# A change to a kernel

A Trainium2 kernel in raw Bass. Each change is traced through the code before it is run; then its result is given, and at the end why.

## The inputs

From the reference program:

~~~python
kernel_name = 'mk_decoder_postln_d1_seqx_r8_4365b9'
~~~

The reference program's inputs, by name, type and shape:

~~~text
x: float32 [8, 128, 128]
ctx_1024: float32 [8, 77, 128]
L0_attn_w_qkv: float32 [128, 3072]
L0_attn_w_conv: float32 [16, 1, 13, 1]
L0_attn_w_fc: float32 [1024, 128]
L0_attn_b_fc: float32 [128]
L0_ffn_gate_w: float32 [128, 8]
L0_ffn_w1: float32 [8, 128, 512]
L0_ffn_b1: float32 [8, 512]
L0_ffn_w2: float32 [8, 512, 128]
L0_ffn_b2: float32 [8, 128]
~~~

## The kernel

This version passes the check below. Parts that the changes do not touch are left out, as marked.

~~~python
from contextlib import ExitStack
import concourse.bass as bass
from concourse import mybir
F32 = mybir.dt.float32
U32 = mybir.dt.uint32
ALU = mybir.AluOpType
ACT = mybir.ActivationFunctionType
AX_X = mybir.AxisListType.X
P = 128
B, N, D = 8, 128, 128
H, DH = 16, 64
M = 32
L = N // M
ITERS = 6
K = 13
S = 77
E, F = 8, 512
FK = F // P
PAIRS = H // 2
HG = H // 4
GROUPS = B * HG
CH = 4
GC = GROUPS // CH
NB = B * N // P + E - 1
EPS = 1e-5
BANK = 512
QKL_BANKS = (6, 7, 0, 1, 4, 5, 6, 7)
WT_BANKS = (4, 5, 0, 1, 6, 7)
GG_VECTOR = (5, 7, 9, 11, 13, 15)
U_VECTOR = (0, 2)
U_SCALAR = (1, 3, 4, 5, 6, 7)
GG_SCALAR = tuple(h for h in range(H) if h not in GG_VECTOR)
ROW = D + 2
NS = 3
LOADS = ((0, 2), (2, 6), (6, NB))
HB = B // 2
DE = D + E
EARLY = 4
XA_BANK = (6, 4)
def cubic_factors():
    r = 4.0
    for _ in range(60):
        r -= (((r - 7) * r + 15) * r - 13) / ((3 * r - 14) * r + 15)
    return r, r - 7, 13 / r
ROOT, QB, QA = cubic_factors()
def program(nc, x, ctx_in, w_qkv, w_conv, w_fc, b_fc, gate_w, w1, b1, w2, b2, out):
    ctx = ExitStack()
    with ctx:
        def sb(name, shape, dtype=F32):
            return ctx.enter_context(nc.sbuf_tensor(name, shape, dtype))
        def sem(name):
            return ctx.enter_context(nc.semaphore(name))
        banks = ctx.enter_context(nc.psum_tensor("banks", [P, 8, BANK], F32))
        bank = [banks[:, i, :] for i in range(8)]
# ... lines 55 to 60 left out
        WT = sb("WT", [P, 3, PAIRS, D])
        wfc = sb("wfc", [P, PAIRS, D])
        NV = sb("NV", [P, H, D])
        qkl = sb("qkl", [P, PAIRS, 2, B * M])
        GG = sb("GG", [P, B, 2, H, M])
# ... lines 66 to 68 left out
        YT = sb("YT", [P, 2, BANK])
        A2 = sb("A2", [P, GROUPS, M])
        A2T = sb("A2T", [P, GROUPS, M])
        V = sb("V", [P, GROUPS, 2, M])
        MM = sb("MM", [P, GROUPS, 2, M])
        GB = sb("GB", [P, GROUPS, M])
# ... lines 75 to 86 left out
        before = sb("before", [P, P])
# ... lines 88 to 100 left out
        CC = gg_flat[:, 0:4096].rearrange("p (b h m) -> p b h m", b=B, h=H)
        U = gg_flat[:, 4096:8192].rearrange("p (b g d) -> p b g d", b=B, g=HG)
        CT = A1[:].rearrange("p b h m -> p (b h m)").rearrange("p (b g n) -> p b g n", b=B, g=HG)
        xTr = GB[:].rearrange("p g m -> p (g m)").rearrange("p (b n) -> p b n", b=B)
        R = E3
# ... lines 106 to 112 left out
        gwc = res[:, D:DE]
        x2e = MM[:].rearrange("p g w m -> p (g w m)")[:, 0:B * ROW].rearrange("p (b c) -> p b c", b=B)
        x2 = x2e[:, :, 0:D]
        b2s = A1[:].rearrange("p b h m -> p (b h m)")[:, 0:E * D].rearrange("p (e d) -> p e d", e=E)
# ... lines 117 to 126 left out
        Q = WT[:].rearrange("p w a d -> p (w a d)")[:, 0:GROUPS * M].rearrange("p (g m) -> p g m", g=GROUPS)
# ... lines 128 to 153 left out
        CT_mm, CT_even, CT_odd = sem("CT_mm"), sem("CT_even"), sem("CT_odd")
        PV_mm, MQ_ready, QM_mm, V_ready = sem("PV_mm"), sem("MQ_ready"), sem("QM_mm"), sem("V_ready")
        U_mm, U_vector, U_scalar = sem("U_mm"), sem("U_vector"), sem("U_scalar")
        attn_mm, var_ready, std_ready, x1_ready = sem("attn_mm"), sem("var_ready"), sem("std_ready"), sem("x1_ready")
# ... lines 158 to 176 left out
        padded = nc.dram_tensor("padded_taps", (H, 2 * P - 1), F32)
        xs_dram = nc.dram_tensor("sorted_tokens", (NB * P, ROW), F32)
        toeplitz = bass.AP(padded, 0, [[1, P], [2 * P - 1, H], [1, N]])
        cols = {}
        at = 0
# ... lines 182 to 193 left out
        def stat(name, lo=0, n=None):
            a, k = cols[name]
            return st[:, a + lo:a + lo + (k if n is None else n)]
        steps = ITERS * CH
        def expert_numbers(engine, lo, hi):
            _, values = nc.values_load_multi_w_load_instructions(expert_u[0:1, lo:hi], engines=[engine], min_val=0,
                                                                 max_val=E - 1)
            return list(values)
        def xa(n):
            return banks[:, XA_BANK[n]:XA_BANK[n] + 2, 0:2 * DE].rearrange("p k (b c) -> p k b c", b=2)
        def xa_of(b):
            return xa(b // HB)[:, b % HB // 2, b % 2, :]
        def slot_rows(t):
            return t.ap().rearrange("(j p) c -> p j c", p=P)
        def GG_stored(h):
            if h in GG_VECTOR:
                return GG_vector, GG_VECTOR.index(h) + 1
            return GG_scalar, GG_SCALAR.index(h) + 1
        def quad(q):
            return slice(M * q, M * (q + 1))
        block = ctx.enter_context(nc.Block())
        @block.sync
# ... lines 216 to 242 left out
        def _(pool):
# ... lines 244 to 275 left out
            for q in range(4):
                eye = ident[quad(q), quad(q)]
                nc.gpsimd.tensor_scalar(eye_a[quad(q), :], eye, QA, None, ALU.mult).then_inc(const_ready, 1)
            pool.wait_ge(const_ready, 1 + E + 4)
            nc.gpsimd.tensor_copy(res[:, 0:D], ident[:]).then_inc(res_ready, 1)
# ... lines 281 to 290 left out
            for b in range(B):
# ... lines 292 to 295 left out
                nc.gpsimd.tensor_tensor(A1[:, b], A1[:, b], stat("rs1", H * b, H).unsqueeze(2)
                                        .broadcast_to([P, H, M]), ALU.mult).then_inc(A1_ready, 1)
            pool.wait_ge(QM_mm, steps)
            nc.gpsimd.memset(xs, 0.0).then_inc(xs_zero, 1)
            pool.wait_ge(counting_ready, 1)
# ... lines 301 to 312 left out
            def deviation(n):
                lo = HB * (n % 2)
                pool.wait_ge(var_ready, n + 1)
                nc.gpsimd.tensor_tensor(stat("rstd", lo, HB), stat("sd", lo, HB), stat("mhalf").broadcast_to([P, HB]),
                                        ALU.pow).then_inc(std_ready, 1)
            def sort_rows(n, lo, hi):
                pool.wait_ge(x2_ready, hi)
                pool.wait_ge(weight_ready, n + 1)
                pool.wait_ge(slot_ready, n + 1)
                for b in range(lo, hi):
                    nc.gpsimd.indirect_dma_start(out=xs_dram.ap(),
                                                 out_offset=bass.IndirectOffsetOnAxis(slot_u[:, b:b + 1], 0),
                                                 in_=x2e[:, b, :], in_offset=None).then_inc(xs_sent, 16)
# ... lines 326 to 328 left out
            pool.wait_ge(number_ready, B)
            sort_rows(0, 0, HB // 2)
            deviation(3)
            sort_rows(0, HB // 2, HB)
            sort_rows(1, HB, B)
            def slot_deviation(j):
                pool.wait_ge(slot_var, j + 1)
                nc.gpsimd.tensor_tensor(stat("rstd", j, 1), stat("sd", j, 1), stat("mhalf"), ALU.pow
                                        ).then_inc(slot_rstd, 1)
            slot_deviation(0)
            for j in range(NB):
                if j + 1 < NB:
                    slot_deviation(j + 1)
                pool.wait_ge(number_ready, B + 1 + sum(j >= lo for lo, _ in LOADS[1:]))
                pool.wait_ge(ys_ready, j + 1)
                nc.gpsimd.indirect_dma_start(out=out.rearrange("b n d -> (b n) d"),
                                             out_offset=bass.IndirectOffsetOnAxis(number_u[:, j:j + 1], 0),
                                             in_=ys[:, j, :], in_offset=None, bounds_check=B * N - 1,
                                             oob_is_err=False).then_inc(rows_sent, 16)
        @block.tensor
        def _(pe):
            mm, tr = nc.tensor.matmul, nc.tensor.transpose
            pe.wait_ge(ident_ready, 1)
            pe.wait_ge(in_x, 16)
            for b in range(B):
                i = tr(bank[b // 4][:, P * (b % 4):P * (b % 4 + 1)], x_sb[:, b, :], ident[:])
                if b % 4 == 3:
                    i.then_inc(xT_mm, 1)
            def weights_transposed(pairs):
                for m in pairs:
                    n = m // 4
                    i = tr(bank[WT_BANKS[n]][:, P * (m % 4):P * (m % 4) + P], wqkv[:, P * m:P * m + P], ident[:])
                if m % 4 == 3:
                    i.then_inc(WT_mm, 1)
            pe.wait_ge(in_wq, 16)
            weights_transposed(range(0, 4))
            weights_transposed(range(4, 8))
            pe.wait_ge(xl_ready, 2)
            pe.wait_ge(in_wk, 16)
            def landmarks(p):
                if p == 2:
                    pe.wait_ge(xT_ready, 2)
                if p == 4:
                    pe.wait_ge(WT_ready, 2)
                if p >= 6:
                    pe.wait_ge(qkl_even if p % 2 == 0 else qkl_odd, 1)
                for w in range(2):
                    i = mm(bank[QKL_BANKS[p]][:, 256 * w:256 * w + 256], wqkv[:, 1024 * w + P * p:1024 * w + P * p + P],
                           xl, start=True, stop=True)
                i.then_inc(qkl_mm, 1)
            def sim2(hg):
                pe.wait_ge(qkl_even, hg + 1)
                pe.wait_ge(qkl_odd, hg + 1)
                for b in range(B):
                    for h in range(4 * hg, 4 * hg + 4):
                        k = slice(DH * (h % 2), DH * (h % 2) + DH)
                        c = ((b % 4) * HG + hg) * M
                        i = mm(bank[2 + b // 4][quad(h % 4), c:c + M], qkl[k, h // 2, 0, M * b:M * b + M],
                               qkl[k, h // 2, 1, M * b:M * b + M], start=True, stop=True)
                    if hg == HG - 1 and b % 4 == 3:
                        i.then_inc(sim2_mm, 1)
            for p in range(PAIRS):
                landmarks(p)
                if p in (3, 5, 7):
                    sim2((p - 3) // 2)
            pe.wait_ge(qkl_even, 2)
            pe.wait_ge(qkl_odd, 2)
            weights_transposed(range(8, 12))
            weights_transposed(range(12, 16))
            sim2(HG - 1)
            pe.wait_ge(in_wv, 16)
            weights_transposed(range(16, 20))
            weights_transposed(range(20, 24))
            pe.wait_ge(WT_ready, 4)
            for h in range(H):
                if h in (2, 3):
                    pe.wait_ge(WT_ready, h + 3)
                if h in (6, 7):
                    pe.wait_ge(sim2_shift, h - 5)
                if h >= 8:
                    pe.wait_ge(*GG_stored(h - 8))
                k = slice(DH * (h % 2), DH * (h % 2) + DH)
                mm(bank[(4 + h) % 8][:, 0:256], WT[k, 0, h // 2, :], qkl[k, h // 2, 1, :], start=True, stop=True)
                mm(bank[(4 + h) % 8][:, 256:512], WT[k, 1, h // 2, :], qkl[k, h // 2, 0, :],
                   start=True, stop=True).then_inc(GG_mm, 1)
            def peaks():
                pe.wait_ge(peak_ready, 1)
                for w in range(2):
                    i = tr(bank[3][0:1, P * w:P * w + P], stat("peak", w, 1), ident[:])
                i.then_inc(peak_mm, 1)
            def scale():
                pe.wait_ge(const_ready, 1)
                pe.wait_ge(cinv_ready, 1)
                mm(bank[3][:, 256:257], ones[:], stat("cinv")[0:1, :], start=True, stop=True).then_inc(c_mm, 1)
            def head_values(n, first, second):
                for p in range(4 * n, 4 * n + 4):
                    for w in range(2):
                        k = slice(DH * w, DH * w + DH)
                        c = P * (p % 4)
                        i = mm(bank[second if w else first][:, c:c + P], WT[k, 2, p, :], wfc[k, p, :],
                               start=True, stop=True)
                i.then_inc(NV_mm, 1)
            def first_contexts():
                for b in range(4):
                    i = tr(bank[0][:, S * b:S * b + S], ctxn[:, b, :], ident[0:S, 0:S])
                i.then_inc(ctxT_mm, 1)
            def small_transposes():
                for b in range(4, B):
                    tr(bank[7][:, S * (b % 4):S * (b % 4) + S], ctxn[:, b, :], ident[0:S, 0:S])
                tr(bank[7][:, 4 * S:4 * S + E * FK], b1n, ident[0:E * FK, 0:E * FK])
                pe.wait_ge(route_const, 3 + 8 + NB + E)
                pe.wait_ge(in_gate, 16)
                mm(bank[7][:, BANK - P - E:BANK - P], ones_pp[:], gw[:], start=True, stop=True)
                mm(bank[7][:, BANK - P:BANK], ones_pp[:], before[:], start=True, stop=True).then_inc(ctxT_mm, 1)
            def squares(n):
                for g in range(16 * n, 16 * n + 16):
                    for q in range(4):
                        t = A2T[quad(q), g, :]
                        i = mm(bank[3 + n][quad(q), M * (g % 16):M * (g % 16) + M], t, t, start=True, stop=True)
                i.then_inc(P0_mm, 1)
            pe.wait_ge(in_wfc, 16)
            pe.wait_ge(*GG_stored(8))
            pe.wait_ge(*GG_stored(11))
            head_values(0, 4, 7)
            pe.wait_ge(in_ctx, 16)
            pe.wait_ge(*GG_stored(12))
            first_contexts()
            pe.wait_ge(GG_scalar, len(GG_SCALAR))
            pe.wait_ge(GG_vector, len(GG_VECTOR))
            pe.wait_ge(xTr_ready, 1)
            for s in range(B + 5):
                if s < B:
                    if s >= 2:
                        pe.wait_ge(sim1_shift, s - 1)
                    mm(bank[1 + s % 2][:], xTr[:, s, :], GG[:, s, 0].rearrange("p h m -> p (h m)"),
                       start=True, stop=True).then_inc(sim1_mm, 1)
                    if s == 0:
                        peaks()
                    if s >= 2:
                        pe.wait_ge(exp3_done, HG * (s - 1))
                    for g in range(HG):
                        i = mm(bank[5 + s % 2][:, N * g:N * g + N], GG[:, s, 1, 4 * g:4 * g + 4].rearrange("p h m -> p (h m)"),
                               xT[:, N * s:N * s + N], start=True, stop=True)
                    i.then_inc(sim3_mm, 1)
                if s == 0:
                    scale()
                    pe.wait_ge(NV_ready, 1)
                    pe.wait_ge(in_b1, 16)
                    small_transposes()
                if s == 1:
                    pe.wait_ge(A2T_ready, 1)
                    pe.wait_ge(c_ready, 1)
                    squares(0)
                if s == 2:
                    pe.wait_ge(ctxT_ready, 1)
                    head_values(1, 0, 4)
                if s == 3:
                    pe.wait_ge(NV_ready, 2)
                    squares(1)
                    pe.wait_ge(b1T_ready, 1)
                if 3 <= s < B + 3:
                    b = s - 3
                    pe.wait_ge(attn3_ready, b + 1)
                    if b >= 1:
                        pe.wait_ge(E3T_ready, b)
                    for g in range(HG):
                        i = tr(bank[7][:, P * g:P * g + P], E3[:, b, g, :], ident[:])
                    i.then_inc(E3T_mm, 1)
                if 4 <= s < B + 4:
                    b = s - 4
                    pe.wait_ge(E3T_ready, b + 1)
                    if b >= 1:
                        pe.wait_ge(YT_ready, b)
                    mm(bank[0][:], x_sb[:, b, :], E3T[:, b % 2, :], start=True, stop=True).then_inc(YT_mm, 1)
                if s >= 5:
                    b = s - 5
                    pe.wait_ge(YT_ready, b + 1)
                    if b < 2:
                        pe.wait_ge(V_ready, 2 * (b + 1))
                    if b >= 2:
                        pe.wait_ge(R_ready, b - 1)
                    for h in range(H):
                        i = mm(bank[3 + b % 2][quad(h % 4), P * (h // 4):P * (h // 4) + P],
                               YT[:, b % 2, M * h:M * h + M], NV[:, h, :], start=True, stop=True)
                    i.then_inc(R_mm, 1)
            def convolution(first):
                for p in range(first, first + 4):
                    if p >= 4:
                        pe.wait_ge(C_even if p % 2 == 0 else C_odd, (p - 4) // 2 + 1)
                    for w in range(2):
                        i = mm(bank[4 + p % 4][:, 256 * w:256 * w + 256], Tt[:, 2 * p + w, :], A1[:, :, 2 * p + w, :],
                               start=True, stop=True)
                    i.then_inc(C_mm, 1)
            pe.wait_ge(W0_ready, 2)
            pe.wait_ge(YT_ready, B)
            pe.wait_ge(sim1_shift, B)
            pe.wait_ge(exp3_done, HG * B)
            pe.wait_ge(R_ready, B - 1)
            pe.wait_ge(in_T, 16)
            pe.wait_ge(A1_ready, B)
            def first_product(c):
                for g in range(GC * c, GC * c + GC):
                    for q in range(4):
                        i = mm(bank[c % 2][quad(q), 64 * (g % GC):64 * (g % GC) + 64], V[quad(q), g, 0, :],
                               V[quad(q), g], start=True, stop=True)
                i.then_inc(PV_mm, 1)
            def second_product(c, last):
                for g in range(GC * c, GC * c + GC):
                    for q in range(4):
                        i = mm(bank[2 + c % 2][quad(q), 64 * (g % GC) + M * last:64 * (g % GC) + 64],
                               Q[quad(q), g, :], MM[quad(q), g, 1 if last else 0:2, :], start=True, stop=True)
                i.then_inc(QM_mm, 1)
            first_product(0)
            first_product(1)
            with pe.Fori(1, ITERS) as r:
                for n in range(CH):
                    pe.wait_ge(V_ready, CH * r + (n - 1))
                    pe.wait_ge(MQ_ready, 2).then_inc(MQ_ready, -2)
                    first_product((n + 2) % CH)
                    second_product(n, False)
            for n in range(CH):
                k = steps - CH + n
                pe.wait_ge(MQ_ready, 2).then_inc(MQ_ready, -2)
                if n < 2:
                    pe.wait_ge(V_ready, k + 3)
                    first_product(n + 2)
                else:
                    if n == 2:
                        pe.wait_ge(R_ready, B)
                    convolution(4 * (n - 2))
                    pe.wait_ge(V_ready, k + 3)
                second_product(n, True)
            pe.wait_ge(C_even, 4)
            pe.wait_ge(C_odd, 4)
            for b in range(B):
                if b >= 4:
                    pe.wait_ge(CT_even if b % 2 == 0 else CT_odd, (b - 4) // 2 + 1)
                for g in range(HG):
                    i = tr(bank[4 + b % 4][:, N * g:N * g + N], CC[:, b, 4 * g:4 * g + 4].rearrange("p h m -> p (h m)"),
                           ident[:])
                i.then_inc(CT_mm, 1)
            def U_stored(b):
                if b in U_VECTOR:
                    return U_vector, U_VECTOR.index(b) + 1
                return U_scalar, U_SCALAR.index(b) + 1
            def values(b):
                if b >= 4:
                    pe.wait_ge(*U_stored(b - 4))
                for g in range(HG):
                    for q in range(4):
                        i = mm(bank[b % 4][quad(q), D * g:D * g + D], V[quad(q), HG * b + g, 1, :],
                               R[quad(q), b, g, :], start=True, stop=True)
                i.then_inc(U_mm, 1)
            def attention_output(b):
                pe.wait_ge(*U_stored(b))
                for g in range(HG):
                    i = mm(bank[4 + b // 4][:, D * (b % 4):D * (b % 4) + D], CT[:, b, g, :], U[:, b, g, :],
                           start=(g == 0), stop=(g == HG - 1))
                if b % 4 == 3:
                    i.then_inc(attn_mm, 1)
            halves = (range(0, B // 2), range(B // 2, B))
            pe.wait_ge(V_ready, steps + CH)
            for b in halves[0]:
                values(b)
            pe.wait_ge(CT_even, 4)
            pe.wait_ge(CT_odd, 4)
            for b in halves[0]:
                attention_output(b)
            for b in halves[1]:
                values(b)
            attention_output(4)
            attention_output(5)
            def transposed(src, ready, n, done):
                for b in halves[n]:
                    pe.wait_ge(ready, b + 1)
                    i = tr(bank[n][:, N * (b % 4):N * (b % 4) + N], src[:, b, :], ident[:])
                i.then_inc(done, 1)
            def context_scores(n):
                pe.wait_ge(x1T_ready, n + 1)
                for b in halves[n]:
                    i = mm(bank[2 + n][0:S, N * (b % 4):N * (b % 4) + N], ctxT[:, b, :], xTn[:, N * b:N * b + N],
                           start=True, stop=True)
                i.then_inc(cs_mm, 1)
            def context_gates():
                pe.wait_ge(ctxT_ready, 2)
                pe.wait_ge(gwc_ready, 1)
                for b in range(B):
                    i = mm(bank[0][0:S, E * b:E * b + E], ctxT[:, b, :], gwc, start=True, stop=True)
                i.then_inc(ctxg_mm, 1)
            def residual(n):
                pe.wait_ge(res_ready, 2)
                for b in halves[n]:
                    at, w = DE * (b % 2), DE * (2 - b % 2)
                    mm(bank[XA_BANK[n] + b % HB // 2][:, at:at + w], xTn[:, N * b:N * b + N], res[:, 0:w],
                       start=(b % 2 == 0), stop=False)
            def context_values(n):
                pe.wait_ge(gx_ready, n + 1)
                pe.wait_ge(ctxe_ready, 1)
                for b in halves[n]:
                    i = mm(xa_of(b), gx[:, b, :], ctxe[:, b, :], start=False, stop=(b % 2 == 1))
                i.then_inc(xa_mm, 1)
            width = (1 + HB) * E
            def earlier_half():
                for b in range(HB):
                    mm(bank[1][:, 0:width], ones_pp[:],
                       stat("gm0", (HB + b) * E, E).unsqueeze(1).broadcast_to([P, 1 + HB, E]), start=(b == 0), stop=False)
                pe.wait_ge(carry_ready, 1)
                mm(bank[1][:, 0:width], ones[:], stat("carry")[0:1, :], start=False, stop=False)
            def ranks(n):
                pe.wait_ge(sel_ready, n + 1)
                mm(bank[n][:, 0:width], before[:], stat(f"gm{n}", HB * E, width), start=(n == 0), stop=False)
                for k in range(1, 1 + HB):
                    i = mm(bank[n][:, 0:width], ones_pp[:], stat(f"gm{n}", (HB - k) * E, width),
                           start=False, stop=(k == HB))
                i.then_inc(rank_mm, 1)
            def sorted_rows(n):
                for b in halves[n]:
                    pe.wait_ge(x2_ready, b + 1)
                    pe.wait_ge(chosen_ready, b + 1)
                    i = mm(bank[3][:, 0:NS * P], x2[:, b, :], chosen[b], start=(b == 0), stop=(b == B - 1))
                if n == 1:
                    i.then_inc(sorted_mm, 1)
            def keep_busy(n):
                for _ in range(n):
                    mm(bank[2][:, 0:P], ones_pp[:], ident[:], start=True, stop=True)
            transposed(x1, x1_ready, 0, x1T_mm)
            attention_output(6)
            attention_output(7)
            context_scores(0)
            context_gates()
            residual(0)
            transposed(x1, x1_ready, 1, x1T_mm)
            context_values(0)
            context_scores(1)
            residual(1)
            ranks(0)
            context_values(1)
            earlier_half()
            keep_busy(5)
            ranks(1)
            keep_busy(3)
            sorted_rows(0)
            keep_busy(4)
            sorted_rows(1)
            def tokens_transposed(j):
                pe.wait_ge(xs_loaded[sum(j >= lo for lo, _ in LOADS[1:])], 16)
                if j >= NS + 2:
                    pe.wait_ge(xsT_ready, j - 1)
                tr(bank[6 + j % 2][:, 0:P], xs[:, j, 0:D], ident[:]).then_inc(xsT_mm, 1)
            pe.wait_ge(expert_ready, 1)
            experts = expert_numbers(mybir.EngineType.PE, 0, EARLY)
            for s in range(NB + 2):
                if NS <= s + 1 < NB:
                    tokens_transposed(s + 1)
                if s < NB:
                    pe.wait_ge(xsT_ready, s + 1)
                    pe.wait_ge(w1b_ready, s + 1)
                    if s >= 3:
                        pe.wait_ge(h_ready, FK * (s - 2))
                    for k in range(FK):
                        i = mm(bank[s % 3][:, P * k:P * k + P], w1b[:, s % 3, P * k:P * k + P], xsT[:, s, :],
                               start=True, stop=True)
                    i.then_inc(up_mm, 1)
                if s == 1:
                    pe.wait_ge(expert_ready, 2)
                if 1 <= s and len(experts) < NB:
                    experts += expert_numbers(mybir.EngineType.PE, len(experts), len(experts) + 1)
                if s >= 2:
                    j = s - 2
                    pe.wait_ge(h_ready, FK * (j + 1))
                    if j >= 2:
                        pe.wait_ge(down_read, j - 1)
                    for k in range(FK):
                        i = mm(bank[4 + j % 2][:, 0:D], hT[:, j % 3, P * k:P * k + P], w2s[:, experts[j], k, :],
                               start=(k == 0), stop=(k == FK - 1))
                    i.then_inc(down_mm, 1)
        @block.scalar
        def _(act):
            for i in range(2):
                act.wait_ge(xl_ready, i + 1)
                nc.scalar.copy(xT[:, BANK * i:BANK * (i + 1)], bank[i][:]).then_inc(xT_ready, 1)
            def weights_transposed(n):
                act.wait_ge(WT_mm, n + 1)
                nc.scalar.copy(WT[:, n // 2, 4 * (n % 2):4 * (n % 2) + 4, :],
                               bank[WT_BANKS[n]][:].rearrange("p (a d) -> p a d", a=4)).then_inc(WT_ready, 1)
            weights_transposed(0)
            weights_transposed(1)
            for p in range(1, PAIRS, 2):
                act.wait_ge(qkl_mm, p + 1)
                nc.scalar.copy(qkl[:, p], bank[QKL_BANKS[p]][:].rearrange("p (w c) -> p w c", w=2)).then_inc(qkl_odd, 1)
            for n in range(2, 6):
                weights_transposed(n)
                if n in (4, 5):
                    i = n - 4
                    act.wait_ge(sim2_shift, i + 1)
                    nc.scalar.activation(A2[:, 16 * i:16 * i + 16], A2[:, 16 * i:16 * i + 16], ACT.Exp,
                                         scale=DH ** -0.5 / L / L).then_inc(sim2_exp, 1)
            for h in GG_SCALAR:
                act.wait_ge(GG_mm, h + 1)
                nc.scalar.copy(GG[:, :, :, h, :].rearrange("p b w m -> p w b m"),
                bank[(4 + h) % 8][:].rearrange("p (w b m) -> p w b m", w=2, b=B)).then_inc(GG_scalar, 1)
            def head_values(n, first, second):
                act.wait_ge(NV_mm, n + 1)
                nc.scalar.copy(NV[:, 8 * n:8 * n + 8:2, :], bank[first][:].rearrange("p (a d) -> p a d", a=4)
                               ).then_inc(ac, 1)
                nc.scalar.copy(NV[:, 8 * n + 1:8 * n + 8:2, :], bank[second][:].rearrange("p (a d) -> p a d", a=4)
                               ).then_inc(NV_ready, 1)
            def contexts(n):
                act.wait_ge(ctxT_mm, n + 1)
                nc.scalar.copy(ctxT[:, 4 * n:4 * n + 4, :],
                               bank[7 * n][:, 0:4 * S].rearrange("p (a s) -> p a s", a=4)).then_inc(ctxT_ready, 1)
            def small_transposes():
                contexts(1)
                nc.scalar.copy(counting[:], bank[7][:, BANK - P:BANK]).then_inc(counting_ready, 1)
                nc.scalar.mul(gwc, bank[7][:, BANK - P - E:BANK - P], -1.0 / D).then_inc(gsum_ready, 1)
                nc.scalar.copy(b1T[:], bank[7][:, 4 * S:4 * S + E * FK]).then_inc(b1T_ready, 1)
            def first_P(n):
                act.wait_ge(P0_mm, n + 1)
                act.wait_ge(c_ready, 1)
                nc.scalar.activation(V[:, 16 * n:16 * n + 16, 0, :],
                                     bank[3 + n][:].rearrange("p (g m) -> p g m", g=16),
                                     ACT.Copy, scale=stat("c")).then_inc(V_ready, 2)
            head_values(0, 4, 7)
            contexts(0)
            for s in range(B + 5):
                if 4 <= s < B + 4:
                    act.wait_ge(YT_mm, s - 3)
                    nc.scalar.copy(YT[:, (s - 4) % 2, :], bank[0][:]).then_inc(YT_ready, 1)
                if s < B:
                    act.wait_ge(sim1_shift, s + 1)
                    nc.scalar.activation(A1[:, s], A1[:, s], ACT.Exp, scale=DH ** -0.5 / L).then_inc(exp1_done, 1)
                    act.wait_ge(max3_ready, s + 1)
# ... lines 761 to 775 left out
            for k in range(steps):
                c, last = k % CH, k >= steps - CH
                if k >= steps - 2:
                    for p in (1, 3) if k == steps - 2 else (5, 7):
                        act.wait_ge(C_mm, p + 1)
                        nc.scalar.copy(CC[:, :, 2 * p:2 * p + 2].rearrange("p b h m -> p h b m"),
                                       bank[4 + p % 4][:].rearrange("p (h b m) -> p h b m", h=2, b=B)
                                       ).then_inc(C_odd, 1)
                act.wait_ge(QM_mm, k + 1)
                ps = bank[2 + c % 2][:].rearrange("p (g w m) -> p g w m", g=GC, w=2)
                if last:
                    nc.scalar.mul(V[:, GC * c:GC * c + GC, 1, :], ps[:, :, 1, :], 0.25).then_inc(V_ready, 1)
                else:
                    nc.scalar.mul(V[:, GC * c:GC * c + GC], ps, 0.25).then_inc(V_ready, 1)
            for b in range(1, B, 2):
                act.wait_ge(CT_mm, b + 1)
                nc.scalar.copy(CT[:, b], bank[4 + b % 4][:].rearrange("p (g n) -> p g n", g=HG)).then_inc(CT_odd, 1)
            def values(b):
                act.wait_ge(U_mm, b + 1)
                nc.scalar.copy(U[:, b], bank[b % 4][:].rearrange("p (g d) -> p g d", g=HG)).then_inc(U_scalar, 1)
            def transposed(n, done, ready):
                act.wait_ge(done, n + 1)
                nc.scalar.copy(xTn[:, BANK * n:BANK * n + BANK], bank[n][:]).then_inc(ready, 1)
            def context_gelu(n):
                act.wait_ge(cs_mm, n + 1)
                nc.scalar.activation(gx[:, 4 * n:4 * n + 4, :], bank[2 + n][0:S, :].rearrange("p (b n) -> p b n", b=4),
                                     ACT.Gelu_apprx_tanh).then_inc(gx_ready, 1)
# ... lines 803 to 807 left out
            def second_norm(n):
                for b in range(HB * n, HB * n + HB):
                    nc.scalar.activation(x2[:, b, :], xa_of(b)[:, 0:D], ACT.Identity, bias=stat("nmr", b, 1),
                                         scale=stat("rstd", b, 1)).then_inc(x2_ready, 1)
            def gate_weights(n):
                act.wait_ge(gate_scaled, n + 1)
                gs = stat("gs", HB * E * n, HB * E)
                nc.scalar.activation(gs, gs, ACT.Exp).then_inc(gate_exp, 1)
# ... lines 816 to 831 left out
            def tokens_transposed(j):
                act.wait_ge(xsT_mm, j - NS + 1)
                nc.scalar.copy(xsT[:, j, :], bank[6 + j % 2][:, 0:P]).then_inc(xsT_ready, 1)
# ... lines 835 to 850 left out
        def _(dve):
            v = nc.vector
            count = [0]
            def step(ins):
                ins.then_inc(ve, 1)
                count[0] += 1
            def settle():
                dve.wait_ge(ve, count[0])
# ... lines 859 to 882 left out
            def GG_copy(h):
                dve.wait_ge(GG_mm, h + 1)
                v.tensor_copy(GG[:, :, :, h, :].rearrange("p b w m -> p w b m"),
                              bank[(4 + h) % 8][:].rearrange("p (w b m) -> p w b m", w=2, b=B)
                              ).then_inc(GG_vector, 1)
# ... lines 888 to 945 left out
            for k in range(steps):
                c, last = k % CH, k >= steps - CH
                g = slice(GC * c, GC * c + GC)
                if k >= CH:
                    dve.wait_ge(V_ready, k + 1)
                else:
                    dve.wait_ge(V_ready, 2 * (c // 2 + 1))
                    dve.wait_ge(W0_ready, c // 2 + 1)
                step(v.scalar_tensor_tensor(out=GB[:, g], in0=V[:, g, 0, :], scalar=QB,
                                            in1=eye_a[:].unsqueeze(1).broadcast_to([P, GC, M]),
                                            op0=ALU.mult, op1=ALU.add))
                dve.wait_ge(PV_mm, k + 1)
                ps = bank[c % 2][:].rearrange("p (g w m) -> p g w m", g=GC, w=2)
                if last:
                    v.scalar_tensor_tensor(out=MM[:, g, 1, :], in0=V[:, g, 1, :], scalar=ROOT, in1=ps[:, :, 1, :],
                                           op0=ALU.mult, op1=ALU.subtract).then_inc(MQ_ready, 1)
                else:
                    v.scalar_tensor_tensor(out=MM[:, g].rearrange("p g w m -> p (g w m)"),
                                           in0=V[:, g].rearrange("p g w m -> p (g w m)"), scalar=ROOT,
                                           in1=bank[c % 2][:], op0=ALU.mult, op1=ALU.subtract).then_inc(MQ_ready, 1)
# ... lines 966 to 977 left out
            def variance(n, rows):
                lo = HB * (n % 2)
                for b in range(lo, lo + HB):
                    step(v.bn_stats(stat("bn", 6 * b, 6), rows(b)))
                settle()
                for b in range(lo, lo + HB):
                    step(v.bn_aggr(stat("mv", 2 * b, 2), stat("bn", 6 * b, 6)))
                settle()
                v.tensor_scalar(stat("sd", lo, HB), mean_var(lo)[:, :, 1], EPS, None, ALU.add).then_inc(var_ready, 1)
            def mean_var(lo):
                return stat("mv", 2 * lo, 2 * HB).rearrange("p (b w) -> p b w", w=2)
            def first_norm(n):
                lo = HB * n
                dve.wait_ge(attn_mm, n + 1)
                step(v.tensor_tensor(y[:, lo:lo + HB, :], xb[:, lo:lo + HB, :],
                                     bank[4 + n][:].rearrange("p (b d) -> p b d", b=HB), ALU.add))
                settle()
                variance(n, lambda b: y[:, b, :])
                dve.wait_ge(std_ready, n + 1)
                for b in range(lo, lo + HB):
                    v.tensor_scalar(x1[:, b, :], y[:, b, :], stat("mv", 2 * b, 1), stat("rstd", b, 1),
                                    ALU.subtract, ALU.mult).then_inc(x1_ready, 1)
            he = [P, HB, E]
            def half(name, n, k=1):
                return stat(name, HB * k * n, HB * k)
            def grid(a):
                return a.rearrange("p (b e) -> p b e", e=E)
            def select(n):
                z = xa(n)[:, :, :, D:DE]
# ... lines 1007 to 1022 left out
            def second_variance(n):
                variance(2 + n, lambda b: xa_of(b)[:, 0:D])
            def shift_and_scale(n):
                dve.wait_ge(std_ready, 3 + n)
                v.tensor_tensor(grid(half("gs", n, E)), grid(half("gp", n, E)),
                                half("rstd", n).unsqueeze(2).broadcast_to(he), ALU.mult).then_inc(gate_scaled, 1)
                v.scalar_tensor_tensor(out=half("nmr", n), in0=mean_var(HB * n)[:, :, 0], scalar=-1.0,
                                       in1=half("rstd", n), op0=ALU.mult, op1=ALU.mult).then_inc(nmr_ready, 1)
            def token_weights(n):
                dve.wait_ge(gate_exp, n + 1)
                step(v.tensor_reduce(half("grs", n), grid(half("gs", n, E)), AX_X, ALU.add))
                settle()
                v.reciprocal(x2e[:, HB * n:HB * n + HB, D], half("grs", n)).then_inc(weight_ready, 1)
# ... lines 1036 to 1038 left out
            def blocks_needed(n, out):
                step(v.tensor_tensor(cmp3, bank[n][:, HB * E:HB * E + E].unsqueeze(2).broadcast_to(ee),
                                     full_at[:].unsqueeze(1).broadcast_to(ee), ALU.is_gt))
                settle()
                step(v.tensor_reduce(stat(out), cmp3, AX_X, ALU.add))
                settle()
                step(v.tensor_tensor(tri, below[:], stat(out).unsqueeze(1).broadcast_to(ee), ALU.mult))
                settle()
            def slots_of(n):
                slots = grid(stat("slots"))
                settle()
                step(v.tensor_tensor(slots, slots, grid(stat(f"gm{n}", HB * E, HB * E)), ALU.mult))
                settle()
                step(v.tensor_reduce(half("slot", n), slots, AX_X, ALU.add))
                settle()
                v.tensor_copy(slot_u[:, HB * n:HB * n + HB], half("slot", n)).then_inc(slot_ready, 1)
# ... lines 1055 to 1087 left out
            def first_experts():
                held = stat("mx1", 0, EARLY * E)[0:1, :].rearrange("p (j e) -> p j e", j=EARLY)
                settle()
                step(v.tensor_tensor(held, stat("cum", 0, E)[0:1, :].unsqueeze(1).broadcast_to([1, EARLY, E]),
                                     block_no[:, 0:EARLY].unsqueeze(2).broadcast_to([1, EARLY, E]), ALU.is_le))
                settle()
                step(v.tensor_reduce(stat("bexp", 0, EARLY)[0:1, :], held, AX_X, ALU.add))
                settle()
                v.tensor_scalar(expert_u[:, 0:EARLY], stat("bexp", 0, EARLY)[0:1, :], float(E - 1), None, ALU.min
                                ).then_inc(expert_ready, 1)
# ... lines 1098 to 1115 left out
            def choose(n):
                for b in range(HB * n, HB * n + HB):
                    v.tensor_scalar(chosen[b], slot_no, stat("slot", b, 1), None, ALU.is_equal).then_inc(chosen_ready, 1)
# ... lines 1119 to 1139 left out
            def first_weights(j):
                v.tensor_copy(w1b[:, j % 3, :], w1s[:, experts[j], :]).then_inc(w1b_ready, 1)
# ... lines 1142 to 1179 left out
INS = ["x", "ctx_1024", "L0_attn_w_qkv", "L0_attn_w_conv", "L0_attn_w_fc", "L0_attn_b_fc", "L0_ffn_gate_w",
       "L0_ffn_w1", "L0_ffn_b1", "L0_ffn_w2", "L0_ffn_b2"]
def kernel(**inputs):
    import numpy as np
    import concourse.bacc as bacc
    from concourse.bass_utils import run_bass_kernel_spmd
    nc = bacc.Bacc("TRN2", target_bir_lowering=False, num_devices=1)
    arrays, args = {}, []
    for name in INS:
        a = np.ascontiguousarray(inputs[name])
        arrays["in_" + name] = a
        args.append(nc.dram_tensor("in_" + name, a.shape, mybir.dt.from_np(a.dtype), kind="ExternalInput").ap())
    args.append(nc.dram_tensor("out_x", (B, N, D), F32, kind="ExternalOutput").ap())
    program(nc, *args)
    r = run_bass_kernel_spmd(nc, [arrays], core_ids=[0])
    return r.results[0]["out_x"]
~~~

## The check

Each version is built for the chip and then run in the instruction-level simulator with its race detector on. The run must end, and the outputs must be finite and agree with the reference within bounds. A version can fail by a data race, a semaphore race, a deadlock, NaN or inf, wrong values, a read of memory that it has not written, or a refusal by the build. The simulator fills memory that was never written with NaN and refuses most reads of bytes that still belong to an earlier tile. The race detector takes semaphore waits and drains, with what follows from them, as order. Queue order serves between TensorE's matmuls and transposes, except in the row-tile case below; on another engine it does not order a compute instruction's write after an earlier compute instruction's read, whatever the distance. It also counts as data races, when nothing orders them, two engines on one PSUM bank and 32-partition quadrant, reads included; two matmuls from different row tiles of one tiling mode into one bank and quadrant; and two Pool instructions in which different Q7 cores both read or both write the same 16 partitions, the cores being counted from each operand's start partition. A wait on an engine's compute instruction covers its earlier compute instructions. Most reads of SBUF or PSUM bytes last written under another tensor's name are refused, padding included.

## Change 1, to the kernel above

~~~diff
--- before.py
+++ after.py
@@ -526,38 +526,51 @@
             pe.wait_ge(R_ready, B - 1)
             pe.wait_ge(in_T, 16)
             pe.wait_ge(A1_ready, B)
+            def first_of(c, n, q):
+                g = GC * c + n
+                return mm(bank[c % 2][quad(q), 64 * n:64 * n + 64], V[quad(q), g, 0, :], V[quad(q), g],
+                          start=True, stop=True)
+            def second_of(c, n, q, last):
+                g, w = GC * c + n, M * last
+                return mm(bank[2 + c % 2][quad((q + 2) % 4), 64 * n + w:64 * n + 64], Q[quad(q), g, :],
+                          MM[quad(q), g, 1 if last else 0:2, :], start=True, stop=True)
             def first_product(c):
-                for g in range(GC * c, GC * c + GC):
+                for n in range(GC):
                     for q in range(4):
-                        i = mm(bank[c % 2][quad(q), 64 * (g % GC):64 * (g % GC) + 64], V[quad(q), g, 0, :],
-                               V[quad(q), g], start=True, stop=True)
+                        i = first_of(c, n, q)
                 i.then_inc(PV_mm, 1)
-            def second_product(c, last):
-                for g in range(GC * c, GC * c + GC):
+            def second_product(c):
+                for n in range(GC):
                     for q in range(4):
-                        i = mm(bank[2 + c % 2][quad(q), 64 * (g % GC) + M * last:64 * (g % GC) + 64],
-                               Q[quad(q), g, :], MM[quad(q), g, 1 if last else 0:2, :], start=True, stop=True)
+                        i = second_of(c, n, q, True)
                 i.then_inc(QM_mm, 1)
+            def both_products(c, d, last):
+                for n in range(GC):
+                    for q in range(4):
+                        i = first_of(c, n, q)
+                    for q in range(4):
+                        j = second_of(d, n, q, last)
+                i.then_inc(PV_mm, 1)
+                j.then_inc(QM_mm, 1)
             first_product(0)
             first_product(1)
             with pe.Fori(1, ITERS) as r:
                 for n in range(CH):
                     pe.wait_ge(V_ready, CH * r + (n - 1))
                     pe.wait_ge(MQ_ready, 2).then_inc(MQ_ready, -2)
-                    first_product((n + 2) % CH)
-                    second_product(n, False)
+                    both_products((n + 2) % CH, n, False)
             for n in range(CH):
                 k = steps - CH + n
                 pe.wait_ge(MQ_ready, 2).then_inc(MQ_ready, -2)
                 if n < 2:
                     pe.wait_ge(V_ready, k + 3)
-                    first_product(n + 2)
+                    both_products(n + 2, n, True)
                 else:
                     if n == 2:
                         pe.wait_ge(R_ready, B)
                     convolution(4 * (n - 2))
                     pe.wait_ge(V_ready, k + 3)
-                second_product(n, True)
+                    second_product(n)
             pe.wait_ge(C_even, 4)
             pe.wait_ge(C_odd, 4)
             for b in range(B):
~~~

### Trace

1. The diff, hunk by hunk.
   - New `first_of(c, n, q)`: one matmul into `bank[c % 2][quad(q), 64n:64n+64]`, reading `V[quad(q), g]`.
   - New `second_of(c, n, q, last)`: one matmul into `bank[2 + c % 2][quad((q + 2) % 4), ...]`, reading `Q` and `MM` at `quad(q)`. The output quadrant has moved by two.
   - `first_product` is rewritten on `first_of`; `second_product(c)` is fixed to `last=True`.
   - New `both_products(c, d, last)`: four first and four second matmuls alternate for each `n`. `PV_mm` goes on the last `i`, `QM_mm` on the last `j`.
   - The `Fori` body and the tail loop call `both_products`; for tail `n >= 2`, `second_product(n)` moves into the else branch.

2. Indices of `first_of`. GROUPS = 8*4 = 32 and GC = 32/4 = 8, so `g = 8c + n` with n in 0..7. The old `g % GC` equals n, so columns 64n..64n+63 and all operands are as before. For `second_of`, `w = M * last` is 0 or 32. With last true the output has 32 columns and `MM[quad(q), g, 1:2, :]` also has 32; with last false both have 64. The shapes agree.

3. Is a 32x32 tile at row 32q and column 32((q+2)%4) legal? The Trainium skill's TensorE page says row and column tiling compose at tile (32i, 32j), the row coming from the operands' start and the column from the output's start. `Q` and `MM` both start at quad(q), and the outputs start at 64, 96, 0, 32. `sim2` already uses unequal row and column starts. Legal.

4. Does the rotated output give wrong values? Trip k=0, chunk 0: the block of head-quadrant 0 lands in PSUM partitions 64..95. ACT runs `nc.scalar.mul(V[:, GC * c:GC * c + GC], ps, 0.25)`, which works partition by partition, so `V[quad(2)]` now holds head-quadrant 0's P and Z together.
   On k=4, `first_of` contracts `V[quad(2), g, 0]` with `V[quad(2), g]` and writes quad(2). `GB` takes `V[:, g, 0, :]` and `eye_a`, and `eye_a` is filled with the same `QA` identity in every quadrant. `MM` is `ROOT * V - bank[c % 2]`, partition by partition. The whole recurrence therefore moves together.

5. The remaining operand is `Q`, whose write falls in lines 966 to 977, left out. `Q` is tagged by `MQ_ready` along with `MM`, while `GB` and the PV bank are its visible sources, all in the rotated frame. Nothing printed brings a fixed-frame tensor such as `A2T` into the loop. The lines are unseen and are not guessed at.

6. Where does the rotation end? `V_ready` in the loop waits for `CH * r + (n - 1)` and the tail for `k + 3`. With k = 4(r-1)+n the two formulas agree, so r runs 1..5, five second products per chunk. The tail adds one per chunk: n = 0, 1 in `both_products`, n = 2, 3 in `second_product`. Six shifts of two make 12, and 12 mod 4 = 0. The final Z is in its own quadrant.

7. The last step writes only `V[..., 1, :]`. `V[..., 0, :]` remains after five shifts, two quadrants off. Who reads it afterwards? `values(b)` takes `V[quad(q), HG * b + g, 1, :]` only. Within the last step, `GB`, PV and `MM` all read the same five-shift frame, so the final product is consistent. With ITERS odd this would have failed; with `ITERS = 6` the identity is restored.

8. Two matmuls from different row tiles into one bank and quadrant? In banks 0 and 1 quadrant q always comes from row tile q. In banks 2 and 3 quadrant Q always comes from row tile (Q+2)%4, in every chunk and trip. The interleaved first and second matmuls use banks n%2 and 2+n%2, never one bank.

9. Neighbours in banks 2 and 3. Before: `squares(0)` wrote bank 3 quadrant q from row tile q. It is followed by `P0_mm`, ACT's `first_P` and `V_ready`, on which the PE waits. `R` in bank 3 uses 128 rows, and `pe.wait_ge(R_ready, B - 1)` covers b=6, the last one in bank 3. `sim1` in bank 2 is covered by `pe.wait_ge(sim1_shift, B)`.
   After: `values(2)` and `values(3)` write quadrant q of banks 2 and 3 from row tile q, a different row tile from `second_of`'s, so queue order would not serve. `pe.wait_ge(V_ready, steps + CH)` asks for 28: two first_P increments of 2 plus 24 ACT copies. All 24 copies are needed, and each follows its `QM_mm`, hence the completed `second_of` matmuls. Ordered.

10. Does interleaving start a second matmul before its data or bank is free? At step k the PE waits `V_ready >= k+3`, meaning ACT copies 0..k-2 are done: bank 2+k%2 has been read out, and V of chunk (n+2)%4 is renewed. It also waits `MQ_ready` 2, so `Q` and `MM` of step k are written and DVE has finished bank k%2, which the new first product for k+2 overwrites. Both waits stood before both products already and still do. In the tail, n=0 and 1 wait for `MQ_ready` and then 23 or 24; n=2 and 3 wait after `convolution`, as before.

11. `PV_mm` sits on `i`, with four `second_of` matmuls behind it. The skill states that MATMULs start and complete in program order, so this increment covers all 32 first matmuls. DVE then reads bank n%2 while the last four writes go to bank 2+n%2: no PSUM conflict. ACT may still read bank 2+(n-1)%2 for step k-1, which is the other bank. DVE may read bank (n+1)%2 for k+1, also apart.

12. SBUF reuse: DVE rewrites `MM`, `GB` and `Q` of chunk n at step k+4 after `V_ready >= k+5`, meaning ACT copy k is done, which waited for `QM_mm >= k+1` on the last `j`. All earlier `second_of` reads precede that one. ACT's overwrite of V at k follows the same `QM_mm`, with `first_of(k)` earlier in the queue. Closed.

13. Counts: `PV_mm` is 2 + 20 + 2 = 24 and `QM_mm` is 20 + 2 + 2 = 24 = `steps`, matching DVE, ACT and Pool's `pool.wait_ge(QM_mm, steps)`. PV now arrives later, but nothing in the second product of k waits on PV of k+2, so no cycle forms. Each matmul has `start=True, stop=True`, and no group stays open across the interleaving, so cleared written-bits matter to none.

14. Weighing: no fault found. The riskiest new access is the rotated output in banks 2 and 3, both for values and for the later row-tile clash with `values`. The first is closed by `ITERS = 6` and the second by `pe.wait_ge(V_ready, steps + CH)`. The unseen `Q` lines leave a small doubt. The forecast is a pass.

Verdict before the run: it passes the check (chance of passing: 92 in 100).

### Result

The version passed the check. It also gave the right result on a Trainium2 chip.

## Why change 1 passed

A near version failed with a data race:

~~~text
PsumBankConflict: PSUM bank conflict (core 0): PE WRITE(banks) and the earlier PE WRITE(banks) both use PSUM bank 2, partitions 32-63, and nothing orders them: the earlier instruction is PE instruction #672 and engine PE is only synchronized with PE instructions through #606. PSUM collision: two Tensor Engine matmuls from different row tiles (stationary operands at SBUF partitions 32 and 0, tiling mode 32x32) write the same PSUM bank quadrant (partitions 32-63 and 32-63) without ordering. The PE array runs different row tiles of one tiling mode concurrently; on trn2 this is NRT error 1004 (PSUM_COLLISION) at 4 or more fp32 columns per matmul and silently wrong sums at 1-2 columns.
[cut]
~~~

From that version to this one (the hunks that bear on the fault; 3 others are left out):

~~~diff
--- before.py
+++ after.py
@@ -527,17 +527,30 @@
             pe.wait_ge(in_T, 16)
             pe.wait_ge(A1_ready, B)
+            def first_of(c, n, q):
+                g = GC * c + n
+                return mm(bank[c % 2][quad(q), 64 * n:64 * n + 64], V[quad(q), g, 0, :], V[quad(q), g],
+                          start=True, stop=True)
+            def second_of(c, n, q, last):
+                g, w = GC * c + n, M * last
+                return mm(bank[2 + c % 2][quad((q + 2) % 4), 64 * n + w:64 * n + 64], Q[quad(q), g, :],
+                          MM[quad(q), g, 1 if last else 0:2, :], start=True, stop=True)
             def first_product(c):
-                for g in range(GC * c, GC * c + GC):
+                for n in range(GC):
                     for q in range(4):
-                        i = mm(bank[c % 2][quad(q), 64 * (g % GC):64 * (g % GC) + 64], V[quad(q), g, 0, :],
-                               V[quad(q), g], start=True, stop=True)
+                        i = first_of(c, n, q)
                 i.then_inc(PV_mm, 1)
-            def second_product(c, last):
-                for g in range(GC * c, GC * c + GC):
+            def second_product(c):
+                for n in range(GC):
                     for q in range(4):
-                        to = (q + (3 if last else 1) * g) % 4
-                        i = mm(bank[2 + c % 2][quad(to), 64 * (g % GC) + M * last:64 * (g % GC) + 64],
-                               Q[quad(q), g, :], MM[quad(q), g, 1 if last else 0:2, :], start=True, stop=True)
+                        i = second_of(c, n, q, True)
                 i.then_inc(QM_mm, 1)
+            def both_products(c, d, last):
+                for n in range(GC):
+                    for q in range(4):
+                        i = first_of(c, n, q)
+                    for q in range(4):
+                        j = second_of(d, n, q, last)
+                i.then_inc(PV_mm, 1)
+                j.then_inc(QM_mm, 1)
             first_product(0)
             first_product(1)
~~~

The rotated output is the riskiest spot. `bank[2 + c % 2][quad((q + 2) % 4), ...]` moves each block by two quadrants, so its output quadrant depends on `q` alone. Output quadrant Q of banks 2 and 3 is therefore always written from row tile (Q+2)%4, for every `g`, trip and chunk, so queue order is enough between those matmuls.

The near version used `to = (q + (3 if last else 1) * g) % 4`. In chunk 0, `g = 0, q = 1` writes quadrant 1 from row 32, and `g = 1, q = 0` writes quadrant 1 from row 0. That fits the message: bank 2, partitions 32-63, "stationary operands at SBUF partitions 32 and 0". The pair is likely these two, since the message names the earlier write only by its instruction number. Its values would have closed too, as 5g + 3g = 8g is 0 mod 4 (not run to that point).

The deciding rule, in both the message and the Trainium skill's PSUM page, is that different row tiles of one tiling mode must not write one bank and quadrant unordered.

Two other places could break. Six shifts of two make 12, so Z returns to its quadrant. The other row-tile mapping in `values(2)` and `values(3)` waits on `pe.wait_ge(V_ready, steps + CH)`, which is 28.

The trace in hindsight. Step 8 decided it, with step 9 for the later clash with `values` and step 6 for the values. The recount agrees: five shifts in `Fori` plus one in the tail, 24 increments each of `PV_mm` and `QM_mm`, and 28 for `V_ready` (two increments of 2 plus 24). Step 5 rested on left-out lines, where `Q` is written, and said so; step 10 also takes that `Q` write and the second `MQ_ready` increment from there. The pass settles that `Q` follows the rotated frame closely enough for the outputs. The chip run settles the row-tile question on hardware for this version only.

To carry over. When matmul outputs are moved to other quadrants, list for each PSUM bank and quadrant which row tiles write it: a shift that is the same for every row tile and block keeps one writer, while one that varies with the block index mixes row tiles that queue order does not separate. Then check that the shifts sum to zero before fixed-frame operands meet the result.
